# A change to a kernel

A Trainium2 kernel in raw Bass. Each change is traced through the code before it is run; then its result is given, and at the end why.

## The inputs

From the reference program:

~~~python
kernel_name = 'mk_gnn_ffn_d1_gnn_r8_36d904'
_drawn_inputs = setup_inputs
def setup_inputs(seed: int=0):
    np.random.seed(seed)
    _w = jnp.asarray
    def _rec_inputs():
        import jax
        import jax.numpy as jnp
        _gk = jax.random.key(seed)
        x = -0.0002117 + 1 * jax.random.normal(jax.random.fold_in(_gk, 1), (1250, 512), jnp.float32)
        src = jax.random.randint(jax.random.fold_in(_gk, 2), (40000,), 0, 1250, jnp.int32)
        dst = jax.random.randint(jax.random.fold_in(_gk, 3), (40000,), 0, 1250, jnp.int32)
        _o = jnp.argsort(dst, stable=True)
        src = src[_o]
        dst = dst[_o]
        return (x, src, dst)
    x, src, dst = _rec_inputs()
    def _L0_gnn_setup():
        import jax, jax.numpy as jnp
        import numpy as np
        N_NODES = 6250
        N_EDGES = 50000
        IN_DIM = 512
        OUT_DIM = 512
        key = jax.random.key(seed)
        k1, k2, k3, k4 = jax.random.split(key, 4)
        x = jax.random.normal(k1, (N_NODES, IN_DIM), dtype=jnp.float32)
        edge_index = jax.random.randint(k2, (2, N_EDGES), 0, N_NODES, dtype=jnp.int64)
        W = jax.random.normal(k3, (OUT_DIM, IN_DIM), dtype=jnp.float32) / np.sqrt(IN_DIM)
        b = jax.random.normal(k4, (OUT_DIM,), dtype=jnp.float32) * 0.01
        return {'x': x, 'edge_index': edge_index, 'W': W, 'b': b}
    _L0_gnn_all = _L0_gnn_setup()
    _L0_gnn_in = {k: v for k, v in _L0_gnn_all.items() if k in ('W', 'b')}
    del _L0_gnn_all
    def _L0_ffn_setup():
        import jax, jax.numpy as jnp
        import numpy as np
        B, T, D = (4, 1024, 512)
        E, F, CAP = (8, 256, 512)
        key = jax.random.key(seed)
        ks = jax.random.split(key, 6)
        s = 0.02
        return {'x': jax.random.normal(ks[0], (B, T, D), dtype=jnp.float32), 'Wr': jax.random.normal(ks[1], (D, E), dtype=jnp.float32) * s, 'W1': jax.random.normal(ks[2], (E, D, F), dtype=jnp.float32) * s, 'b1': jax.random.normal(ks[3], (E, F), dtype=jnp.float32) * s, 'W2': jax.random.normal(ks[4], (E, F, D), dtype=jnp.float32) * s, 'b2': jax.random.normal(ks[5], (E, D), dtype=jnp.float32) * s}
    _L0_ffn_all = _L0_ffn_setup()
    _L0_ffn_in = {k: v for k, v in _L0_ffn_all.items() if k in ('Wr', 'W1', 'b1', 'W2', 'b2')}
    del _L0_ffn_all
    return {'x': x, 'src': src, 'dst': dst, 'L0_gnn_W': _L0_gnn_in['W'], 'L0_gnn_b': _L0_gnn_in['b'], 'L0_ffn_Wr': _L0_ffn_in['Wr'], 'L0_ffn_W1': _L0_ffn_in['W1'], 'L0_ffn_b1': _L0_ffn_in['b1'], 'L0_ffn_W2': _L0_ffn_in['W2'], 'L0_ffn_b2': _L0_ffn_in['b2']}
def setup_inputs(seed=0):
    import zlib
    import numpy as np
    out = dict(_drawn_inputs(seed))
    spreads = {}
    factors = {'L0_gnn_b': 8.0,
     'L0_ffn_Wr': 8.0,
     'L0_ffn_W1': 8.0,
     'L0_ffn_b1': 52.506,
     'L0_ffn_W2': 8.0,
     'L0_ffn_b2': 64.0}
    for name, (base, spread) in spreads.items():
        noise = np.random.default_rng([zlib.crc32(name.encode()), seed]).standard_normal(out[name].shape)
        drawn = base * np.exp(spread * noise) if base else spread * noise
        out[name] = jnp.asarray(drawn.astype(out[name].dtype))
    for name, factor in factors.items():
        out[name] = (out[name] * factor).astype(out[name].dtype)
    return out
~~~

## The kernel

This version passes the check below. Parts that the changes do not touch are left out, as marked.

~~~python
from contextlib import ExitStack
import numpy as np
import concourse.bass as bass
from concourse import mybir
ALU = mybir.AluOpType
ACT = mybir.ActivationFunctionType
AX = mybir.AxisListType
F32 = mybir.dt.float32
F32R = mybir.dt.float32r
F16 = mybir.dt.float16
I32 = mybir.dt.int32
P = 128
EPS = 1e-5
ROUND = 12582912.0
def gnn_ffn(nc, x, src, dst, gnn_W, gnn_b, Wr, W1, b1, W2, b2, out):
    N, D = x.shape
    E = src.shape[0]
    NX, _, F = W1.shape
    KC = D // P
    FC = F // P
    TP = 125
    T = N // TP
    CAP = min(512, N)
    ROW = E // TP
    WIN = 10
    NW = N // WIN
    HC = 3
    SLOT = HC * P
    NCH = NW * HC
    NB = 5
    WB = NW // NB
    CB = WB * HC
    GW = 5
# ... lines 34 to 39 stand in the diff
    SPLIT = [(0, 120), (120, TP)]
    TG = [(0, 4), (4, 8), (8, 10)]
    assert T * TP == N and TP * ROW == E and NX * G16 == P and NW <= P and NB * WB == NW
    with ExitStack() as ctx:
        def sb(name, shape, dt):
            return ctx.enter_context(nc.sbuf_tensor(name, shape, dt))
        def sem(name):
            return ctx.enter_context(nc.semaphore(name))
        ident = sb("ident", [P, P], F32)
        ident16 = sb("ident16", [P, P], F16)
        ones = sb("ones", [P, P], F32)
        ones16 = sb("ones16", [P, P], F16)
        blk = sb("blk", [P, P], F32)
# ... lines 53 to 62 left out
        keyN = sb("keyN", [P, NCH + 1], F16)
        bn = sb("bn", [TP, T, 6], F32)
        mv = sb("mv", [TP, T, 2], F32)
        rstd = sb("rstd", [TP, 3, T], F32)
# ... lines 67 to 69 left out
        degp = sb("degp", [TP, T, NB * 2], F32)
        dis = sb("dis", [TP, 4, T], F32)
        tot = sb("tot", [TP, 2], F32)
        flag = sb("flag", [1, 2], I32)
        bn2 = sb("bn2", [TP, 2, 6], F32)
        mv2 = sb("mv2", [TP, T, 2], F32)
# ... lines 76 to 81 stand in the diff
        wtok = sb("wtok", [TP, T, NX], F32)
        inv_bc = sb("inv_bc", [TP, D], F32)
        onesr = sb("onesr", [1, P], F32R)
        brow = sb("brow", [1, 2, D], F32R)
        base = (nc.sbuf_base + 63) // 64 * 64
        plan = {}
        def at(name, shape, dt, off):
            size = int(np.prod(shape[1:])) * (2 if dt == F16 else 4)
            plan[name] = (off, off + size)
            return nc.alloc_sbuf_tensor_at(name, shape, dt, offset=base + off)
# ... lines 92 to 104 stand in the diff
        grow16 = at("grow16", [TP, ROW], F16, end("grow"))
        gd = at("gd", [NW, SLOT], I32, end("grow16"))
        gs = at("gs", [NW, SLOT], I32, end("gd"))
        ek = at("ek", [NW, 4, SLOT], F32, end("gs"))
        ek16 = at("ek16", [NW, 2, SLOT], F16, end("ek"))
# ... lines 110 to 119 stand in the diff
        iota_n = at("iota_n", [TP, N], F32, end("srcq_f"))
# ... lines 121 to 126 stand in the diff
        xn2 = at("xn2", [TP, 2, D], F32, end("XTl"))
        WrN = at("WrN", [P, KC, NX], F32, end("xn2"))
        Wrh = at("Wrh", [P, KC, NX, G16], F32R, end("WrN"))
        Wrl = at("Wrl", [P, KC, NX, G16], F32R, end("Wrh"))
        LG = at("LG", [P, N], F32, end("Wrl"))
# ... lines 132 to 135 left out
        W1h, W1l, W2h, W2l = [], [], [], []
        for n, off in enumerate((plan["HB"][0], plan["OHN"][0])):
            W1h.append(at(f"W1h{n}", [P, KC, F], F32R, off))
            W1l.append(at(f"W1l{n}", [P, KC, F], F32R, end(f"W1h{n}")))
# ... lines 140 to 151 stand in the diff
        TR = banks[0:2]
        psX = ctx.enter_context(nc.psum_tensor("psX", [P, 3, 512], F32))
        psY = ctx.enter_context(nc.psum_tensor("psY", [P, 2, 512], F32))
# ... lines 155 to 160 stand in the diff
        s_x = [sem(f"s_x{i}") for i in range(5)]
        s_W = sem("s_W")
# ... lines 163 to 169 left out
        s_grow = sem("s_grow")
        s_start = sem("s_start")
        s_gath = sem("s_gath")
        s_ek = sem("s_ek")
        s_kps = sem("s_kps")
# ... lines 175 to 181 left out
        s_std = sem("s_std")
        s_nmr = sem("s_nmr")
# ... lines 184 to 187 left out
        s_bc = sem("s_bc")
        s_bcv = sem("s_bcv")
# ... lines 190 to 192 left out
        s_blk = sem("s_blk")
        s_m = sem("s_m")
# ... lines 195 to 200 stand in the diff
        s_gend = sem("s_gend")
        s_tot = sem("s_tot")
# ... lines 203 to 215 left out
        s_res = sem("s_res")
# ... lines 217 to 231 left out
        s_lg = sem("s_lg")
        s_max = sem("s_max")
        s_exp = sem("s_exp")
        s_ind = sem("s_ind")
        s_m16 = sem("s_m16")
# ... lines 237 to 245 left out
        s_w1l = sem("s_w1l")
        s_w2l = sem("s_w2l")
        s_mm1 = sem("s_mm1")
        s_gelu = sem("s_gelu")
        s_hh = sem("s_hh")
        s_hl = sem("s_hl")
        s_mm2 = sem("s_mm2")
# ... lines 253 to 259 stand in the diff
        dst_v = dst.rearrange("(r c) -> r c", c=ROW)
        src_v = src.rearrange("(r c) -> r c", c=ROW)
        block = ctx.enter_context(nc.Block())
        @block.sync
        def _(sp):
# ... lines 265 to 270 stand in the diff
                sp.dma_start(src_e[a:b, :], src_v[a:b, :]).then_inc(s_src, 16)
            sp.dma_start(b1row[:], b1.rearrange("e (f p) -> (e f) p", p=P)).then_inc(s_b1, 16)
            sp.wait_ge(s_counts, 1)
            for i in range(5):
                for a, b in SPLIT:
                    sp.dma_start(X1[a:b, 2 * i:2 * i + 2, :], x_v[a:b, 2 * i:2 * i + 2, :]).then_inc(s_x1[i], 16)
                if i == 0:
                    sp.dma_start(WrN[:], Wr.rearrange("(c p) e -> p c e", p=P)).then_inc(s_Wr, 16)
            for e in range(NX):
                if e >= 2:
                    sp.wait_ge(s_w1l, e - 1)
# ... lines 282 to 297 left out
        def _(pool):
# ... lines 299 to 316 left out
            pool.memset(blk[:], 1.0).then_inc(s_blk, 1)
# ... lines 318 to 321 left out
            pool.affine_select(out=blk_v, in_=blk_v, compare_op=ALU.is_ge, fill=0.0, base=0,
                               pattern=[[-G16, NX], [0, G16]], channel_multiplier=1).then_inc(s_blk, 1)
# ... lines 324 to 329 stand in the diff
                pool.iota(iota_n[:], pattern=[[1, N]], base=0, channel_multiplier=0,
                          allow_small_or_imprecise_dtypes=True).then_inc(s_giota, 1)
            pool.wait_ge(s_counts, 1)
            pool.memset(b2z[:], 0.0).then_inc(s_b2z, 1)
            def low(to, full, high, done):
                pool.tensor_tensor(to, full, high.bitcast(F32), ALU.subtract).then_inc(done, 1)
            def low_w1(e):
                if e >= 2:
                    pool.wait_ge(s_mm1, NP * (e - 1))
# ... lines 339 to 361 left out
        def _(act):
# ... lines 363 to 365 left out
            for c in range(KC):
                if c:
                    act.wait_ge(s_ssq, c)
                act.activation(Wsq[:], Wn[:, c, :], ACT.Square, accum_out=wsc[:, 0, c:c + 1]).then_inc(s_ssq, 1)
            act.wait_ge(s_ssq, KC)
# ... lines 371 to 379 stand in the diff
                act.wait_ge(s_tr, c + 1)
                act.activation(WTh[:, c, :], TR[c % 2][:], ACT.Copy).then_inc(s_hi, 1)
            def high_x(t):
# ... lines 383 to 385 left out
                act.activation(XNh[:, t % 2, :, :].rearrange("p a c -> p (a c)"), TR[t % 2][:, 0:KC * TP],
                               ACT.Copy).then_inc(s_hi, 1)
# ... lines 388 to 409 stand in the diff
                    for q in range(T):
                        to = AT[0:TP, q, d0:d0 + (g1 - g0) * GW * WIN].rearrange("p (g w d) -> p g w d", w=GW, d=WIN)
                        last = act.activation(to, ps[:, q], ACT.Copy, accum_out=degp[:, q, 2 * b + k:2 * b + k + 1])
                    last.then_inc(s_at, 1)
            act.wait_ge(s_counts, 1)
            act.activation(dis[:, 2, :], dis[:, 1, :], ACT.Sqrt).then_inc(s_droot, 1)
            act.wait_ge(s_dis, 1)
            for t in range(T):
                act.activation(HDh[:, t, :], HB[:, t, :], ACT.Copy, scale=dis[:, 3, t:t + 1]).then_inc(s_hdh, 1)
            def high_w1(e):
                if e >= 2:
                    act.wait_ge(s_mm1, NP * (e - 1))
# ... lines 422 to 432 left out
            def root2(t):
                act.wait_ge(s_var2, t + 1)
                act.activation(rs2[:, 1, t:t + 1], rs2[:, 0, t:t + 1], ACT.Sqrt).then_inc(s_std2, 1)
# ... lines 436 to 441 left out
            def high_x2(t):
                act.wait_ge(s_tr2, t + 1)
# ... lines 444 to 461 stand in the diff
            act.wait_ge(s_b1c, 1)
            for e in range(NX):
                for i, (f, a, b) in enumerate(PIECES):
                    n = e * NP + i
                    act.wait_ge(s_mm1, n + 1)
# ... lines 467 to 470 left out
                    act.activation(HG[:, i % 2, 0:b - a], psX[:, i % 3, 0:b - a], ACT.Gelu,
                                   bias=b1col[:, e * FC + f:e * FC + f + 1]).then_inc(s_gelu, 1)
# ... lines 473 to 479 left out
        def _(dve):
            chain = [0]
            def link(ins):
                chain[0] += 1
                ins.then_inc(s_link, 1)
                dve.wait_ge(s_link, chain[0])
# ... lines 486 to 488 left out
            dve.tensor_scalar(diag16[:], ident16[0:TP, 0:TP], dst_e[:, 0:1], None, ALU.mult).then_inc(s_diag, 1)
            def stats(t):
                dve.wait_ge(s_x[t // 2], 32)
# ... lines 492 to 501 stand in the diff
                                         ALU.mult).then_inc(s_nmr, 1)
            dve.wait_ge(s_rowps, 1)
            dve.wait_ge(s_const, 3)
            link(dve.tensor_scalar(cmp16[0:TP, 0:TP], psS[0:TP, 0:TP], win0[0:TP, :], None, ALU.is_lt, ALU.add,
                                   accum_out=sm[0:TP, 0:1]))
            link(dve.tensor_scalar(sm[0:TP, 1:2], sm[0:TP, 0:1], -1.0, 0.0, ALU.add, ALU.max))
# ... lines 508 to 513 stand in the diff
                                   accum_out=sm[0:TP, 2:3]))
            link(dve.scalar_tensor_tensor(sm[0:TP, 3:4], sm[0:TP, 1:2], float(ROW), sm[0:TP, 2:3], ALU.mult, ALU.add))
            link(dve.tensor_scalar(sm[0:TP, 4:5], sm[0:TP, 3:4], float(E - SLOT), None, ALU.min))
            dve.tensor_copy(smi[0:NW, 1:2], sm[0:NW, 4:5]).then_inc(s_start, 1)
# ... lines 518 to 525 left out
            for c in range(KC):
                dve.tensor_scalar(Wn[:, c, :], Wn[:, c, :], wsc[:, 6, c:c + 1], None, ALU.mult).then_inc(s_wscale, 1)
            for c in range(KC):
# ... lines 529 to 537 stand in the diff
            link(dve.tensor_scalar(ek[:, 1, :], gs[:], 1.0 / TP, 0.5 / TP - 0.5, ALU.mult, ALU.add))
            link(dve.tensor_scalar(ek[:, 2, :], ek[:, 1, :], ROUND, -ROUND, ALU.add, ALU.add))
# ... lines 540 to 546 stand in the diff
            def low_x(t):
                dve.wait_ge(s_hi, KC + t + 1)
# ... lines 549 to 593 stand in the diff
            general = dve.value_load(flag[0:1, 0:1], min_val=0, max_val=1)
# ... lines 595 to 600 stand in the diff
                with dve.Fori(0, T) as q:
                    dve.wait_ge(s_gsrc, q + 1)
                    dve.wait_ge(s_gmm, q * (5 * ROW // 2) + 1)
                    dve.tensor_scalar(srcq_f[:], src_f[:], iota_n[:, bass.ds(q * TP, 1)], None,
                                      ALU.subtract).then_inc(s_gsrc, 1)
                    dve.wait_ge(s_gsrc, q + 2)
                    dve.tensor_copy(junk[:, 0:1], win0[:])
                    with dve.Fori(0, 5) as d:
                        with dve.Fori(0, ROW // 2) as c:
                            step = (q * 5 + d) * (ROW // 2) + c
                            dve.wait_ge(s_gmm, step + 1)
                            for k in range(2):
                                dve.tensor_scalar(ohs[:, k, 0:TP], iota_n[:, 0:TP], srcq_f[:, bass.ds(c * 2 + k, 1)],
                                                  None, ALU.is_equal)
                                last = dve.tensor_scalar(ohd[:, k, :], iota_n[:, bass.ds(d * DC, DC)],
# ... lines 616 to 627 left out
                for t in range(T):
                    own = AT2[0:TP, t, t * TP:(t + 1) * TP]
# ... lines 630 to 653 left out
            def low_x2(t):
                dve.wait_ge(s_hi2, t + 1)
                to = XTl[:, :, t * TP:(t + 1) * TP]
                dve.tensor_tensor(to, TR[t % 2][:, 0:KC * TP].rearrange("p (c n) -> p c n", c=KC),
                                  XTh[:, :, t * TP:(t + 1) * TP].bitcast(F32), ALU.subtract).then_inc(s_lo2, 1)
            for t in range(T):
# ... lines 660 to 664 left out
                dve.scalar_tensor_tensor(tmp, H[t % 2][0:TP, :], 0.0, inv_bc[:], ALU.max, ALU.mult).then_inc(s_res, 1)
                dve.wait_ge(s_res, t + 1)
                link(dve.scalar_tensor_tensor(X1[:, t, :], tmp, dis[:, 3, t:t + 1], X1[:, t, :], ALU.mult, ALU.add))
# ... lines 668 to 687 stand in the diff
            link(dve.tensor_scalar(lows[:, 0, 1:2], sel[:, 5:6], 1.0 / G16, None, ALU.mult))
            for r in range(ROUNDS):
# ... lines 690 to 703 stand in the diff
            dve.wait_ge(s_exp, 1)
            link(dve.tensor_tensor_scan(LG[:], CL[:], CL[:], 0.0, ALU.bypass, ALU.add))
            link(dve.scalar_tensor_tensor(LG[:], LG[:], sel[:, 8:9], CL[:], ALU.is_le, ALU.mult))
            link(dve.tensor_tensor(LG[:], LG[:], GE[:], ALU.add))
            link(dve.reciprocal(sel[:, 9:10], sel[:, 2:3]))
            dve.scalar_tensor_tensor(EX[:], EX[:], sel[:, 9:10], LG[:], ALU.mult, ALU.mult).then_inc(s_w, 1)
# ... lines 710 to 719 left out
            for e in range(NX):
                for t in range(T):
# ... lines 722 to 725 left out
                    dve.scalar_tensor_tensor(X1[:, t, :], O4[n % 4][0:TP, :], wtok[:, t, e:e + 1], X1[:, t, :],
                                             ALU.mult, ALU.add).then_inc(s_acc, 1)
        @block.tensor
        def _(pe):
            pe.wait_ge(s_diag, 1)
            pe.wait_ge(s_const, 1)
            pe.matmul(psS[0:TP, 0:TP], ones16[0:TP, 0:TP], diag16[:], start=True, stop=True).then_inc(s_rowps, 1)
            pe.wait_ge(s_gb, 16)
            pe.wait_ge(s_ident, 2)
# ... lines 735 to 740 stand in the diff
                    pe.wait_ge(s_wscale, o + 1)
                    last = pe.transpose(TR[c % 2][:, o * P:(o + 1) * P], Wn[:, o, c * P:(c + 1) * P], ident[:])
                last.then_inc(s_tr, 1)
            pe.wait_ge(s_wscale, KC + 1)
            pe.wait_ge(s_const, 3)
            for k in range(2):
                for c in range(KC):
                    last = pe.matmul(H[k][0:TP, c * P:(c + 1) * P], ones[:, 0:TP], dscale[:, k, c, :], start=True, stop=True)
            last.then_inc(s_bc, 1)
            def turn(t):
                pe.wait_ge(s_xn, t + 1)
                pe.wait_ge(s_lo, KC + t - 1)
                for c in range(KC):
                    last = pe.transpose(TR[t % 2][:, c * TP:(c + 1) * TP], HB[:, t, c * P:(c + 1) * P],
                                        ident[0:TP, 0:TP])
                last.then_inc(s_tr, 1)
            def project(t):
                pe.wait_ge(s_lo, KC + t + 1)
                if t < 2:
                    pe.wait_ge(s_bcv, 2)
                else:
                    pe.wait_ge(s_hb, t - 1)
                for n, (a, w) in enumerate(((XNh, WTh), (XNl, WTh), (XNh, WTl))):
                    for c in range(KC):
                        last = pe.matmul(H[t % 2][0:TP, :], a[:, t % 2, c, :], w[:, c, :],
                                         start=(n == 0 and c == 0), stop=False)
                for k in range(2):
                    last = pe.matmul(H[t % 2][0:TP, :], onesr[:, 0:TP], brow[:, k, :], start=False, stop=(k == 1))
# ... lines 769 to 780 stand in the diff
                    turn(t + 2)
            pe.wait_ge(s_m, TP)
# ... lines 783 to 789 stand in the diff
                    for g in range(g0, g1):
# ... lines 791 to 798 stand in the diff
            pe.wait_ge(s_flag, 1)
            general = pe.value_load(flag[0:1, 0:1], min_val=0, max_val=1)
            with pe.If(general):
                DC = N // 5
                pe.matmul(psS[0:1, 0:1], tot[:, 0:1], ones[0:TP, 0:1], start=True, stop=True).then_inc(s_gmm, 1)
                with pe.Fori(0, T) as q:
                    with pe.Fori(0, 5) as d:
# ... lines 806 to 812 left out
                        with pe.Fori(1, ROW // 2) as c:
                            pe.wait_ge(s_goh, group * (ROW // 2) + c + 1)
                            pe.matmul(psS[0:TP, 0:DC], ohs[:, 0, 0:TP], ohd[:, 0, :], start=False, stop=False,
                                      skip_group_check=True)
# ... lines 817 to 822 stand in the diff
                if t >= 2:
                    pe.wait_ge(s_res, t - 1)
                cols = slice(t * TP, (t + 1) * TP)
                for q in range(T):
                    for n, part in enumerate((HDh, HDl)):
                        if t == 0:
                            pe.wait_ge((s_hdh, s_hdl)[n], q + 1)
                        if q == T - 1 and n == 1:
                            with pe.If(general):
                                for q2 in range(T):
                                    for part2 in (HDh, HDl):
                                        pe.matmul(H[t % 2][0:TP, :], AT2[0:TP, q2, cols], part2[:, q2, :], start=False,
                                                  stop=False, skip_group_check=True)
                        last = pe.matmul(H[t % 2][0:TP, :], AT[0:TP, q, cols], part[:, q, :],
                                         start=(q == 0 and n == 0), stop=(q == T - 1 and n == 1))
                last.then_inc(s_agg, 1)
            def turn2(t):
                pe.wait_ge(s_xn2, t + 1)
                if t >= 2:
                    pe.wait_ge(s_lo2, t - 1)
                for c in range(KC):
                    last = pe.transpose(TR[t % 2][:, c * TP:(c + 1) * TP], xn2[:, t % 2, c * P:(c + 1) * P],
                                        ident[0:TP, 0:TP])
                last.then_inc(s_tr2, 1)
            def logits(g):
# ... lines 848 to 886 stand in the diff
                for t in range(T):
                    n = e * T + t
                    if n >= 4:
                        pe.wait_ge(s_acc, n - 3)
                    for k, (z, w) in enumerate(((Hh, W2h), (Hl, W2h), (Hh, W2l))):
                        for f in range(FC):
                            last = pe.matmul(O4[n % 4][0:TP, :], z[:, e % 2, f, t * TP:(t + 1) * TP],
# ... lines 894 to 901 stand in the diff
                    last = pe.transpose(O4[g][0:TP, (t - t0) * P:(t - t0 + 1) * P], EX[:, t * TP:(t + 1) * TP], ident[:])
                last.then_inc(s_wT, 1)
            pe.wait_ge(s_b2, 16)
            pe.wait_ge(s_wtok, 3)
            for t in range(T):
                if t >= 4:
                    pe.wait_ge(s_b2a, t - 3)
                pe.matmul(O4[t % 4][0:TP, :], EX[:, t * TP:(t + 1) * TP], b2z[:], start=True, stop=True).then_inc(s_b2p, 1)
            pe.wait_ge(s_b2a, T)
# ... lines 911 to 917 stand in the diff
    from concourse.bass_utils import run_bass_kernel_spmd as _run
# ... lines 919 to 927 left out
~~~

## The check

Each version is built for the chip and then run in the instruction-level simulator with its race detector on. The run must end, and the outputs must be finite and agree with the reference within bounds. A version can fail by a data race, a semaphore race, a deadlock, NaN or inf, wrong values, a read of memory that it has not written, or a refusal by the build. The simulator fills memory that was never written with NaN and refuses most reads of bytes that still belong to an earlier tile. The race detector takes semaphore waits and drains, with what follows from them, as order. Queue order serves between TensorE's matmuls and transposes, except in the row-tile case below; on another engine it does not order a compute instruction's write after an earlier compute instruction's read, whatever the distance. It also counts as data races, when nothing orders them, two engines on one PSUM bank and 32-partition quadrant, reads included; two matmuls from different row tiles of one tiling mode into one bank and quadrant; and two Pool instructions in which different Q7 cores both read or both write the same 16 partitions, the cores being counted from each operand's start partition. A wait on an engine's compute instruction covers its earlier compute instructions. Most reads of SBUF or PSUM bytes last written under another tensor's name are refused, padding included.

## Change 1, to the kernel above

~~~diff
--- before.py
+++ after.py
@@ -34,6 +34,8 @@
     KEYS = WIN + 2
     NK = T * WIN
     SETS = [(0, 3), (3, 5)]
+    NROOM = 272
+    NPARTS = [(0, 2 * CB), (2 * CB, NROOM), (NROOM, NCH)]
     HSCALE = 16384.0
     G16 = 16
     ROUNDS = 7
@@ -76,6 +78,7 @@
         rs2 = sb("rs2", [TP, 4, T], F32)
         b1row = sb("b1row", [NX * FC, P], F32)
         b1col = sb("b1col", [P, NX * FC], F32)
+        mx = sb("mx", [P, 8], F32)
         sel = sb("sel", [P, 16], F32)
         cnt = sb("cnt", [P, ROUNDS, 4], F32)
         lows = sb("lows", [P, ROUNDS + 1, 2], F32)
@@ -92,13 +95,15 @@
         def end(name):
             return (plan[name][1] + 63) // 64 * 64
         AT = at("AT", [P, T, N + 6], F16, 0)
-        HB = at("HB", [TP, T, D], F32, end("AT"))
-        XNh = at("XNh", [P, 2, KC, TP], F32R, end("HB"))
+        XNh = at("XNh", [P, 2, KC, TP], F32R, 0)
         XNl = at("XNl", [P, 2, KC, TP], F32R, end("XNh"))
         WTh = at("WTh", [P, KC, D], F32R, end("XNl"))
         WTl = at("WTl", [P, KC, D], F32R, end("WTh"))
-        OHM = at("OHM", [P, P, NCH], F16, end("WTl"))
-        OHN = at("OHN", [P, 2, NK, CB], F16, end("OHM"))
+        assert end("WTl") <= end("AT")
+        HB = at("HB", [TP, T, D], F32, end("AT"))
+        OHM = at("OHM", [P, P, NCH], F16, end("HB"))
+        OHN = at("OHN", [P, NK, NROOM], F16, end("OHM"))
+        room = nc.sbuf_usable_end - base
         Wn = at("Wn", [P, KC, D], F32, plan["OHN"][0])
         Wsq = at("Wsq", [P, D], F32, end("Wn"))
         grow = at("grow", [TP, ROW], I32, end("Wsq"))
@@ -110,10 +115,9 @@
         dscale = at("dscale", [P, 2, KC, P], F32, end("ek16"))
         cmp16 = at("cmp16", [TP, ROW], F16, end("dscale"))
         assert end("cmp16") <= end("OHN")
-        HDh = at("HDh", [TP, T, D], F16, plan["XNh"][0])
+        HDh = at("HDh", [TP, T, D], F16, plan["OHN"][0])
         HDl = at("HDl", [TP, T, D], F16, end("HDh"))
-        assert end("HDl") <= plan["OHM"][0]
-        AT2 = at("AT2", [P, T, N + 6], F16, plan["OHN"][0])
+        AT2 = at("AT2", [P, T, N + 6], F16, end("HDl"))
         dst_f = at("dst_f", [TP, ROW], F32, plan["OHM"][0])
         src_f = at("src_f", [TP, ROW], F32, end("dst_f"))
         srcq_f = at("srcq_f", [TP, ROW], F32, end("src_f"))
@@ -121,6 +125,7 @@
         ohs = at("ohs", [TP, 2, P], F16, end("iota_n"))
         ohd = at("ohd", [TP, 2, N // 5], F16, end("ohs"))
         atp = at("atp", [TP, N // 5], F32, end("ohd"))
+        assert end("AT2") <= room
         X1 = at("X1", [TP, T, D], F32, plan["OHM"][0])
         XTh = at("XTh", [P, KC, N], F32R, end("X1"))
         XTl = at("XTl", [P, KC, N], F32R, end("XTh"))
@@ -140,12 +145,12 @@
             W2h.append(at(f"W2h{n}", [P, FC, D], F32R, end(f"W1l{n}")))
             W2l.append(at(f"W2l{n}", [P, FC, D], F32R, end(f"W2h{n}")))
         Hh = at("Hh", [P, 2, FC, N], F32R, 0)
-        Hl = at("Hl", [P, 2, FC, N], F32R, plan["XNh"][0])
         HG = at("HG", [P, 2, 512], F32, end("W2l0"))
-        assert end("Hh") <= plan["HB"][0] and end("Hl") <= plan["OHM"][0] and end("HG") <= plan["XNh"][0]
-        EX = at("EX", [P, N], F32, end("W2l1"))
+        assert end("Hh") <= plan["HB"][0] and end("HG") <= plan["OHM"][0]
+        Hl = at("Hl", [P, 2, FC, N], F32R, end("W2l1"))
+        EX = at("EX", [P, N], F32, end("Hl"))
         GE = at("GE", [P, N], F32, end("EX"))
-        assert end("GE") <= end("OHN"), (end("GE"), end("OHN"))
+        assert end("GE") <= room
         CL = at("CL", [P, N], F32, end("Hh"))
         assert end("CL") <= plan["HB"][0]
         banks = [ctx.enter_context(nc.psum_tensor(f"bank{i}", [P, 512], F32)) for i in range(3)]
@@ -155,6 +160,7 @@
         H = [banks[2], psY[:, 0, :]]
         O4 = [banks[0], banks[1], banks[2], psY[:, 0, :]]
         psS = psY[:, 1, :]
+        LP = [psX[:, 2, :], psY[:, 0, :], banks[2]]
         psS16 = psS.bitcast(F16)
         AB = [psX, psY]
         s_dst = sem("s_dst")
@@ -195,6 +201,8 @@
         s_n = sem("s_n")
         s_set = sem("s_set")
         s_at = sem("s_at")
+        s_at2 = sem("s_at2")
+        s_own = sem("s_own")
         s_src = sem("s_src")
         s_gsrc = sem("s_gsrc")
         s_gp = sem("s_gp")
@@ -253,7 +261,8 @@
         s_acc = sem("s_acc")
         s_out = sem("s_out")
         sets = len(SETS)
-        PIECES = [(f, a, b) for f in range(FC) for a, b in ((0, 500), (500, 1000), (1000, N))]
+        PIECES = [(f, a, b) for a, b in ((0, 500), (500, 1000), (1000, N)) for f in range(FC)]
+        TURNS = {2: {7: 0}, 3: {9: 1}, 4: {}, 5: {4: 2}, 6: {7: 3}, 7: {9: 4}, 8: {11: 5}, 10: {6: 6}}
         NP = len(PIECES)
         x_v = x.rearrange("(t p) d -> p t d", p=TP)
         out_v = out.rearrange("(t p) d -> p t d", p=TP)
@@ -265,6 +274,8 @@
             for a, b in SPLIT:
                 sp.dma_start(dst_e[a:b, :], dst_v[a:b, :]).then_inc(s_dst, 16)
             for i in range(5):
+                if i == 1:
+                    sp.wait_ge(s_grow, 16)
                 for a, b in SPLIT:
                     sp.dma_start(HB[a:b, 2 * i:2 * i + 2, :], x_v[a:b, 2 * i:2 * i + 2, :]).then_inc(s_x[i], 16)
             for a, b in SPLIT:
@@ -324,6 +335,13 @@
             pool.wait_ge(s_blk, 3)
             pool.affine_select(out=blk_v, in_=blk_v, compare_op=ALU.is_ge, fill=0.0, base=G16 - 1,
                                pattern=[[G16, NX], [0, G16]], channel_multiplier=-1).then_inc(s_blk, 1)
+            for b in range(NB):
+                pool.wait_ge(s_at, min(2 * b + 2, 2 * NB - 1))
+                if b == NB - 1:
+                    pool.wait_ge(s_at2, 1)
+                for t in (2 * b, 2 * b + 1):
+                    own = AT[0:TP, t, t * TP:(t + 1) * TP]
+                    pool.tensor_tensor(own, own, ident16[0:TP, 0:TP], ALU.add).then_inc(s_own, 1)
             pool.wait_ge(s_flag, 1)
             general = pool.value_load(flag[0:1, 0:1], min_val=0, max_val=1)
             with pool.If(general):
@@ -371,9 +389,9 @@
             act.activation(wsc[:, 1, :], wsc[:, 0, :], ACT.Sqrt, scale=float(D)).then_inc(s_wroot, 1)
             def root(g):
                 act.wait_ge(s_var, g + 1)
-                act.activation(rstd[:, 1, 5 * g:5 * g + 5], rstd[:, 0, 5 * g:5 * g + 5], ACT.Sqrt).then_inc(s_std, 1)
+                act.activation(rstd[:, 1, 2 * g:2 * g + 2], rstd[:, 0, 2 * g:2 * g + 2], ACT.Sqrt).then_inc(s_std, 1)
             def norm(t):
-                act.wait_ge(s_nmr, t // 5 + 1)
+                act.wait_ge(s_nmr, t // 2 + 1)
                 act.activation(HB[:, t, :], HB[:, t, :], ACT.Identity, bias=nmr[:, t:t + 1],
                                scale=rstd[:, 2, t:t + 1]).then_inc(s_xn, 1)
             def high_w(c):
@@ -388,22 +406,25 @@
             def hidden(t):
                 act.wait_ge(s_h, t + 1)
                 act.activation(HB[:, t, :], H[t % 2][0:TP, :], ACT.Copy).then_inc(s_hb, 1)
-            root(0)
+            for g in range(3):
+                root(g)
             for c in range(KC):
                 high_w(c)
-            for t in range(3):
-                norm(t)
+            norm(0)
+            norm(1)
             for t in range(T):
                 high_x(t)
-                if t == 1:
-                    root(1)
-                if t + 3 < T:
-                    norm(t + 3)
+                if t + 2 < T:
+                    norm(t + 2)
+                if t < 2:
+                    root(t + 3)
                 if t >= 1:
                     hidden(t - 1)
             hidden(T - 1)
             for b in range(NB):
                 for k, (g0, g1) in enumerate(SETS):
+                    if 2 * b + k == 2 * NB - 2:
+                        continue
                     act.wait_ge(s_set, 2 * b + k + 1)
                     ps = AB[k][0:TP, :, 0:GW * NK].rearrange("p g (w q d) -> p q g w d", q=T, d=WIN)
                     d0 = (b * 5 + g0) * GW * WIN
@@ -444,18 +465,19 @@
                 act.activation(XTh[:, :, t * TP:(t + 1) * TP],
                                TR[t % 2][:, 0:KC * TP].rearrange("p (c n) -> p c n", c=KC), ACT.Copy).then_inc(s_hi2, 1)
             for t in range(T):
+                if t >= 2:
+                    high_x2(t - 2)
                 root2(t)
                 norm2(t)
                 if t == 4:
                     high_w1(0)
                 if t == 5:
                     high_w2(0)
-                if t >= 1:
-                    high_x2(t - 1)
+            high_x2(T - 2)
             high_x2(T - 1)
             for g, (t0, t1) in enumerate(TG):
                 act.wait_ge(s_lgp, g + 1)
-                act.activation(LG[:, t0 * TP:t1 * TP], psX[:, g, 0:(t1 - t0) * TP], ACT.Copy).then_inc(s_lg, 1)
+                act.activation(LG[:, t0 * TP:t1 * TP], LP[g][:, 0:(t1 - t0) * TP], ACT.Copy).then_inc(s_lg, 1)
             act.wait_ge(s_max, 1)
             act.activation(EX[:], LG[:], ACT.Exp, bias=sel[:, 1:2], accum_out=sel[:, 2:3]).then_inc(s_exp, 1)
             high_w1(1)
@@ -492,10 +514,10 @@
                 link(dve.bn_stats(bn[:, t, :], HB[:, t, :]))
                 link(dve.bn_aggr(mv[:, t, :], bn[:, t, :]))
             def variances(g):
-                a, b = 5 * g, 5 * g + 5
+                a, b = 2 * g, 2 * g + 2
                 dve.tensor_scalar(rstd[:, 0, a:b], mv[:, a:b, 1], EPS, None, ALU.add).then_inc(s_var, 1)
             def scales(g):
-                a, b = 5 * g, 5 * g + 5
+                a, b = 2 * g, 2 * g + 2
                 dve.wait_ge(s_std, g + 1)
                 link(dve.reciprocal(rstd[:, 2, a:b], rstd[:, 1, a:b]))
                 dve.scalar_tensor_tensor(nmr[:, a:b], mv[:, a:b, 0], -1.0, rstd[:, 2, a:b], ALU.mult,
@@ -508,6 +530,7 @@
             dve.tensor_copy(smi[0:TP, 0:1], sm[0:TP, 1:2]).then_inc(s_rr, 1)
             for t in range(2):
                 stats(t)
+            variances(0)
             dve.wait_ge(s_grow, 16)
             link(dve.tensor_copy(grow16[:], grow[:]))
             link(dve.tensor_scalar(cmp16[:], grow16[:], win0[0:TP, :], None, ALU.is_lt, ALU.add,
@@ -529,9 +552,13 @@
                 dve.tensor_scalar(dscale[:, 0, c, :], ident[:], wsc[:, 7, c:c + 1], None, ALU.mult)
                 last = dve.tensor_scalar(dscale[:, 1, c, :], ident[:], wsc[:, 5, c:c + 1], None, ALU.mult)
             last.then_inc(s_wscale, 1)
-            for t in range(2, 5):
-                stats(t)
-            variances(0)
+            def pair(g):
+                stats(2 * g)
+                stats(2 * g + 1)
+                variances(g)
+            pair(1)
+            scales(0)
+            pair(2)
             dve.wait_ge(s_gath, 32)
             link(dve.tensor_scalar(ek[:, 0, :], gd[:], win0[0:NW, :], None, ALU.subtract))
             link(dve.tensor_scalar(ek[:, 0, :], ek[:, 0, :], -1.0, float(WIN), ALU.max, ALU.min))
@@ -540,7 +567,6 @@
             dve.scalar_tensor_tensor(ek16[:, 0, :], ek[:, 2, :], -float(TP), gs[:], ALU.mult, ALU.add).then_inc(s_ek, 1)
             dve.scalar_tensor_tensor(ek16[:, 1, :], ek[:, 2, :], float(KEYS), ek[:, 0, :], ALU.mult,
                                      ALU.add).then_inc(s_ek, 1)
-            scales(0)
             def low_w(c):
                 dve.wait_ge(s_hi, c + 1)
                 dve.tensor_tensor(WTl[:, c, :], TR[c % 2][:], WTh[:, c, :].bitcast(F32), ALU.subtract).then_inc(s_lo, 1)
@@ -549,45 +575,56 @@
                 dve.tensor_tensor(XNl[:, t % 2, :, :].rearrange("p a c -> p (a c)"), TR[t % 2][:, 0:KC * TP],
                                   XNh[:, t % 2, :, :].rearrange("p a c -> p (a c)").bitcast(F32),
                                   ALU.subtract).then_inc(s_lo, 1)
-            for c in range(KC):
-                low_w(c)
-            dve.wait_ge(s_bc, 1)
-            dve.tensor_copy(onesr[:], ones[0:1, :])
-            link(dve.tensor_copy(brow[:, 0, :], H[0][0:1, :]))
-            dve.tensor_tensor(brow[:, 1, :], H[0][0:1, :], brow[:, 0, :].bitcast(F32), ALU.subtract).then_inc(s_bcv, 1)
-            dve.tensor_copy(inv_bc[:], H[1][0:TP, :]).then_inc(s_bcv, 1)
-            for t in range(5, T):
-                stats(t)
-            variances(1)
-            low_x(0)
+            def bias_row():
+                dve.wait_ge(s_bc, 1)
+                dve.tensor_copy(onesr[:], ones[0:1, :])
+                link(dve.tensor_copy(brow[:, 0, :], H[0][0:1, :]))
+                dve.tensor_tensor(brow[:, 1, :], H[0][0:1, :], brow[:, 0, :].bitcast(F32),
+                                  ALU.subtract).then_inc(s_bcv, 1)
+                dve.tensor_copy(inv_bc[:], H[1][0:TP, :]).then_inc(s_bcv, 1)
+            low_w(0)
+            low_w(1)
             dve.wait_ge(s_kps, 1)
             for k, to in ((0, keyM), (1, keyN)):
                 last = dve.tensor_copy(to[:, 0:NCH].rearrange("p (w h) -> p h w", h=HC),
                                        psS16[:, k * HC * (NW + 1):(k + 1) * HC * (NW + 1)].rearrange(
                                            "p (h w) -> p h w", h=HC)[:, :, 0:NW])
             link(last)
-            scales(1)
-            done = 1
+            between = {1: (low_w, 2), 4: (low_w, 3), 7: (low_x, 0), 8: (scales, 1), 9: (bias_row,), 12: (pair, 3),
+                       18: (low_x, 1), 20: (scales, 2), 26: (pair, 4), 30: (scales, 3), 36: (low_x, 2), 40: (scales, 4),
+                       54: (low_x, 3), 71: (low_x, 4), 88: (low_x, 5), 105: (low_x, 6), 122: (low_x, 7),
+                       TP + 26: (low_x, 8), TP + 53: (low_x, 9)}
+            def aside(j):
+                if j in between:
+                    step, *which = between[j]
+                    step(*which)
             for j in range(TP):
                 dve.tensor_scalar(OHM[:, j, :], keyM[:, 0:NCH], float(j), None, ALU.is_equal).then_inc(s_m, 1)
-                if j % 12 == 11 and done < T:
-                    low_x(done)
-                    done += 1
-            for b in range(NB):
-                if b >= 2:
-                    dve.wait_ge(s_set, 2 * b - 2)
+                aside(j)
+            for n0, n1 in NPARTS:
+                if n0 == NROOM:
+                    dve.wait_ge(s_set, 4)
                 for n in range(NK):
                     key = float(n // WIN * KEYS + n % WIN)
-                    last = dve.tensor_scalar(OHN[:, b % 2, n, :], keyN[:, b * CB:(b + 1) * CB], key, None, ALU.is_equal)
+                    last = dve.tensor_scalar(OHN[:, n, n0 % NROOM:(n1 - 1) % NROOM + 1], keyN[:, n0:n1], key, None,
+                                             ALU.is_equal)
+                    if n0 == 0:
+                        aside(TP + n)
                 last.then_inc(s_n, 1)
-            dve.wait_ge(s_at, 2 * NB)
+            dve.wait_ge(s_set, 2 * NB - 1)
+            ps = psX[0:TP, :, 0:GW * NK].rearrange("p g (w q d) -> p q g w d", q=T, d=WIN)
+            g0, g1 = SETS[0]
+            d0 = (NB - 1) * 5 * GW * WIN
+            for q in range(T):
+                to = AT[0:TP, q, d0:d0 + (g1 - g0) * GW * WIN].rearrange("p (g w d) -> p g w d", w=GW, d=WIN)
+                last = dve.tensor_scalar(to, ps[:, q], 1.0, None, ALU.mult, ALU.add,
+                                         accum_out=degp[:, q, 2 * NB - 2:2 * NB - 1])
+            last.then_inc(s_at2, 1)
+            dve.wait_ge(s_at2, 1)
+            dve.wait_ge(s_at, 2 * NB - 1)
             link(dve.tensor_reduce(dis[:, 0, :], degp[:], AX.X, ALU.add))
             dve.tensor_reduce(tot[:, 0:1], dis[:, 0, :], AX.X, ALU.add).then_inc(s_tot, 1)
             link(dve.tensor_scalar(dis[:, 1, :], dis[:, 0, :], 1.0, None, ALU.add))
-            for t in range(T):
-                own = AT[0:TP, t, t * TP:(t + 1) * TP]
-                last = dve.tensor_tensor(own, own, ident16[0:TP, 0:TP], ALU.add)
-            link(last)
             dve.wait_ge(s_totps, 1)
             dve.tensor_scalar(flag[:, 0:1], psS[0:1, 0:1], float(E), None, ALU.not_equal).then_inc(s_flag, 1)
             dve.wait_ge(s_flag, 1)
@@ -595,6 +632,7 @@
             with dve.If(general):
                 dve.wait_ge(s_src, 32)
                 dve.wait_ge(s_giota, 1)
+                dve.wait_ge(s_own, T)
                 dve.tensor_copy(dst_f[:], dst_e[:]).then_inc(s_gev, 1)
                 dve.tensor_copy(src_f[:], src_e[:]).then_inc(s_gsrc, 1)
                 DC = N // 5
@@ -668,20 +706,26 @@
                 link(dve.bn_stats(bn2[:, t % 2, :], X1[:, t, :]))
                 link(dve.bn_aggr(mv2[:, t, :], bn2[:, t % 2, :]))
                 dve.tensor_scalar(rs2[:, 0, t:t + 1], mv2[:, t, 1:2], EPS, None, ALU.add).then_inc(s_var2, 1)
+                if t >= 2:
+                    low_x2(t - 2)
                 dve.wait_ge(s_std2, t + 1)
                 link(dve.reciprocal(rs2[:, 2, t:t + 1], rs2[:, 1, t:t + 1]))
                 dve.scalar_tensor_tensor(rs2[:, 3, t:t + 1], mv2[:, t, 0:1], -1.0, rs2[:, 2, t:t + 1], ALU.mult,
                                          ALU.mult).then_inc(s_nmr2, 1)
-                if t >= 1:
-                    low_x2(t - 1)
+            low_x2(T - 2)
             low_x2(T - 1)
             dve.wait_ge(s_b1T, 1)
             dve.tensor_copy(b1col[:], psS[:, 256:256 + NX * FC]).then_inc(s_b1c, 1)
-            dve.wait_ge(s_lg, len(TG))
-            dve.tensor_reduce(sel[:, 0:1], LG[:], AX.X, ALU.max)
-            link(dve.tensor_reduce(lows[:, 0, 0:1], LG[:], AX.X, ALU.min))
+            for g, (t0, t1) in enumerate(TG):
+                dve.wait_ge(s_lg, g + 1)
+                cols = LG[:, t0 * TP:t1 * TP]
+                dve.tensor_reduce(mx[:, g:g + 1], cols, AX.X, ALU.max)
+                last = dve.tensor_reduce(mx[:, 4 + g:5 + g], cols, AX.X, ALU.min)
+            link(last)
+            dve.tensor_reduce(sel[:, 0:1], mx[:, 0:len(TG)], AX.X, ALU.max)
+            link(dve.tensor_reduce(lows[:, 0, 0:1], mx[:, 4:4 + len(TG)], AX.X, ALU.min))
             dve.tensor_scalar(sel[:, 1:2], sel[:, 0:1], -1.0, None, ALU.mult).then_inc(s_max, 1)
-            link(dve.tensor_tensor(sel[:, 3:4], sel[:, 0:1], lows[:, 0, 0:1], ALU.subtract))
+            dve.tensor_tensor(sel[:, 3:4], sel[:, 0:1], lows[:, 0, 0:1], ALU.subtract)
             link(dve.scalar_tensor_tensor(sel[:, 4:5], lows[:, 0, 0:1], -1.0, sel[:, 0:1], ALU.mult, ALU.max))
             link(dve.tensor_scalar(sel[:, 4:5], sel[:, 4:5], 1e-6, 1e-30, ALU.mult, ALU.add))
             link(dve.scalar_tensor_tensor(sel[:, 5:6], sel[:, 3:4], 1.001, sel[:, 4:5], ALU.mult, ALU.add))
@@ -690,14 +734,16 @@
                 link(dve.scalar_tensor_tensor(cnt[:, r, 0:1], jcol[:, 0:1], lows[:, r, 1:2], lows[:, r, 0:1], ALU.mult,
                                               ALU.add))
                 link(dve.tensor_scalar(GE[:], LG[:], cnt[:, r, 0:1], None, ALU.is_ge, ALU.add, accum_out=cnt[:, r, 1:2]))
-                dve.tensor_scalar(cnt[:, r, 2:3], cnt[:, r, 1:2], float(CAP), None, ALU.is_ge).then_inc(s_ind, 1)
+                dve.tensor_scalar(cnt[:, r, 2:3], cnt[:, r, 1:2], float(CAP), -1.0 / G16, ALU.is_ge,
+                                  ALU.add).then_inc(s_ind, 1)
+                link(dve.tensor_scalar(lows[:, r + 1, 1:2], lows[:, r, 1:2], 1.0 / G16, None, ALU.mult))
                 dve.wait_ge(s_m16, r + 1)
-                link(dve.tensor_scalar(cnt[:, r, 3:4], psS[:, 300 + r:301 + r], -1.0, None, ALU.add))
-                link(dve.tensor_scalar(lows[:, r + 1, 1:2], lows[:, r, 1:2], 1.0 / G16, None, ALU.mult))
-                link(dve.scalar_tensor_tensor(lows[:, r + 1, 0:1], cnt[:, r, 3:4], lows[:, r, 1:2], lows[:, r, 0:1],
-                                              ALU.mult, ALU.add))
+                link(dve.scalar_tensor_tensor(lows[:, r + 1, 0:1], psS[:, 300 + r:301 + r], lows[:, r, 1:2],
+                                              lows[:, r, 0:1], ALU.mult, ALU.add))
             low_t, step = lows[:, ROUNDS, 0:1], lows[:, ROUNDS - 1, 1:2]
-            link(dve.scalar_tensor_tensor(sel[:, 6:7], step, 2.0, low_t, ALU.mult, ALU.add))
+            link(dve.scalar_tensor_tensor(sel[:, 10:11], low_t, -1.0, low_t, ALU.mult, ALU.max))
+            link(dve.scalar_tensor_tensor(sel[:, 11:12], sel[:, 10:11], 1.2e-7, low_t, ALU.mult, ALU.add))
+            link(dve.scalar_tensor_tensor(sel[:, 6:7], step, 2.0, sel[:, 11:12], ALU.mult, ALU.add))
             link(dve.tensor_scalar(GE[:], LG[:], sel[:, 6:7], None, ALU.is_ge, ALU.add, accum_out=sel[:, 7:8]))
             link(dve.scalar_tensor_tensor(CL[:], LG[:], low_t, GE[:], ALU.is_ge, ALU.subtract))
             link(dve.tensor_scalar(sel[:, 8:9], sel[:, 7:8], -1.0, float(CAP), ALU.mult, ALU.add))
@@ -735,6 +781,14 @@
             pe.wait_ge(s_rr, 1)
             pe.transpose(psS[:, 256:256 + KC], gb4[:], ident[0:KC, 0:KC]).then_inc(s_gbT, 1)
             for c in range(KC):
+                if c == 2:
+                    pe.wait_ge(s_ek, 2)
+                    for k in range(2):
+                        for h in range(HC):
+                            to = (k * HC + h) * (NW + 1)
+                            last = pe.transpose(psS16[:, to:to + NW], ek16[:, k, h * P:(h + 1) * P],
+                                                ident16[0:NW, 0:NW])
+                    last.then_inc(s_kps, 1)
                 if c >= 2:
                     pe.wait_ge(s_lo, c - 1)
                 for o in range(KC):
@@ -769,12 +823,6 @@
                 last.then_inc(s_h, 1)
             turn(0)
             turn(1)
-            pe.wait_ge(s_ek, 2)
-            for k in range(2):
-                for h in range(HC):
-                    to = (k * HC + h) * (NW + 1)
-                    last = pe.transpose(psS16[:, to:to + NW], ek16[:, k, h * P:(h + 1) * P], ident16[0:NW, 0:NW])
-            last.then_inc(s_kps, 1)
             for t in range(T):
                 project(t)
                 if t + 2 < T:
@@ -783,7 +831,7 @@
             pe.wait_ge(s_pad, 1)
             pe.wait_ge(s_hb, T)
             for b in range(NB):
-                pe.wait_ge(s_n, b + 1)
+                pe.wait_ge(s_n, sum(n0 < (b + 1) * CB for n0, _ in NPARTS[:2]))
                 for k, (g0, g1) in enumerate(SETS):
                     if b:
                         pe.wait_ge(s_at, 2 * b - 1 + k)
@@ -791,8 +839,10 @@
                         for w in range(GW):
                             for h in range(HC):
                                 i = (g * GW + w) * HC + h
+                                if b * CB + i == NROOM:
+                                    pe.wait_ge(s_n, len(NPARTS))
                                 last = pe.matmul(AB[k][:, g - g0, w * NK:(w + 1) * NK], OHM[:, :, b * CB + i],
-                                                 OHN[:, b % 2, :, i], start=(h == 0), stop=(h == HC - 1))
+                                                 OHN[:, :, (b * CB + i) % NROOM], start=(h == 0), stop=(h == HC - 1))
                     last.then_inc(s_set, 1)
             pe.wait_ge(s_tot, 1)
             pe.matmul(psS[0:1, 0:1], tot[:, 0:1], ones[0:TP, 0:1], start=True, stop=True).then_inc(s_totps, 1)
@@ -817,6 +867,7 @@
                             pe.matmul(psS[0:TP, 0:DC], ohs[:, 1, 0:TP], ohd[:, 1, :], start=False, stop=False,
                                       skip_group_check=True).then_inc(s_gmm, 1)
             pe.wait_ge(s_counts, 1)
+            pe.wait_ge(s_own, T)
             pe.wait_ge(s_b1, 16)
             pe.transpose(psS[:, 256:256 + NX * FC], b1row[:], ident[0:NX * FC, 0:NX * FC]).then_inc(s_b1T, 1)
             def aggregate(t):
@@ -848,39 +899,47 @@
                 t0, t1 = TG[g]
                 pe.wait_ge(s_lo2, t1)
                 pe.wait_ge(s_wrs, 1)
+                if g:
+                    pe.wait_ge(s_res, T)
                 cols = slice(t0 * TP, t1 * TP)
                 for n, (w, a) in enumerate(((Wrh, XTh), (Wrl, XTh), (Wrh, XTl))):
                     for c in range(KC):
-                        last = pe.matmul(psX[:, g, 0:(t1 - t0) * TP], w[:, c, :, :].rearrange("p e j -> p (e j)"),
+                        last = pe.matmul(LP[g][:, 0:(t1 - t0) * TP], w[:, c, :, :].rearrange("p e j -> p (e j)"),
                                          a[:, c, cols], start=(n == 0 and c == 0), stop=(n == 2 and c == KC - 1))
                 last.then_inc(s_lgp, 1)
-            aggregate(0)
-            for t in range(1, T):
+            def hidden_piece(e, i, rounds=()):
+                f, a, b = PIECES[i]
+                n = e * NP + i
+                if n == 0:
+                    pe.wait_ge(s_w1l, 1)
+                elif n == 2:
+                    pe.wait_ge(s_lg, 1)
+                elif n >= 3:
+                    pe.wait_ge(s_gelu, n - 2)
+                for k, (w, z) in enumerate(((W1h, XTh), (W1l, XTh), (W1h, XTl))):
+                    for c in range(KC):
+                        last = pe.matmul(psX[:, i % 3, 0:b - a], w[e % 2][:, c, f * P:(f + 1) * P],
+                                         z[:, c, a:b], start=(k == 0 and c == 0), stop=(k == 2 and c == KC - 1))
+                        if (k * KC + c) in rounds:
+                            r = rounds[k * KC + c]
+                            pe.wait_ge(s_ind, r + 1)
+                            pe.matmul(psS[:, 300 + r:301 + r], blk[:], cnt[:, r, 2:3], start=True, stop=True
+                                      ).then_inc(s_m16, 1)
+                last.then_inc(s_mm1, 1)
+            def hidden_layer(e):
+                pe.wait_ge(s_w1l, e + 1)
+                for i in range(NP):
+                    hidden_piece(e, i)
+            for t in range(T):
                 aggregate(t)
-                turn2(t - 1)
-                if t == 6:
-                    logits(0)
+                if t >= 2:
+                    turn2(t - 2)
+            logits(0)
+            turn2(T - 2)
+            hidden_piece(0, 0)
             turn2(T - 1)
             logits(1)
             logits(2)
-            def hidden_layer(e, rounds):
-                pe.wait_ge(s_w1l, e + 1)
-                for i, (f, a, b) in enumerate(PIECES):
-                    n = e * NP + i
-                    if n >= 3:
-                        pe.wait_ge(s_gelu, n - 2)
-                    elif n == 0:
-                        pe.wait_ge(s_lg, len(TG))
-                    for k, (w, z) in enumerate(((W1h, XTh), (W1l, XTh), (W1h, XTl))):
-                        for c in range(KC):
-                            last = pe.matmul(psX[:, i % 3, 0:b - a], w[e % 2][:, c, f * P:(f + 1) * P],
-                                             z[:, c, a:b], start=(k == 0 and c == 0), stop=(k == 2 and c == KC - 1))
-                    last.then_inc(s_mm1, 1)
-                    if i < len(rounds):
-                        r = rounds[i]
-                        pe.wait_ge(s_ind, r + 1)
-                        pe.matmul(psS[:, 300 + r:301 + r], blk[:], cnt[:, r, 2:3], start=True, stop=True
-                                  ).then_inc(s_m16, 1)
             def output_layer(e):
                 pe.wait_ge(s_w2l, e + 1)
                 pe.wait_ge(s_hl, NP * (e + 1))
@@ -894,8 +953,10 @@
                                              w[e % 2][:, f, :], start=(k == 0 and f == 0), stop=(k == 2 and f == FC - 1))
                     last.then_inc(s_mm2, 1)
             pe.wait_ge(s_blk, 4)
-            hidden_layer(0, range(0, 4))
-            hidden_layer(1, range(4, ROUNDS))
+            for n in range(1, 2 * NP):
+                if n == NP:
+                    pe.wait_ge(s_w1l, 2)
+                hidden_piece(n // NP, n % NP, TURNS.get(n, {}))
             pe.wait_ge(s_w, 1)
             for g, (t0, t1) in enumerate(TG):
                 for t in range(t0, t1):
@@ -911,7 +972,7 @@
             for e in range(NX):
                 output_layer(e)
                 if e + 2 < NX:
-                    hidden_layer(e + 2, ())
+                    hidden_layer(e + 2)
 _INS = ['x', 'src', 'dst', 'L0_gnn_W', 'L0_gnn_b', 'L0_ffn_Wr', 'L0_ffn_W1', 'L0_ffn_b1', 'L0_ffn_W2', 'L0_ffn_b2']
 def kernel(**inputs):
     import concourse.bacc as _bacc
~~~

### Trace

1. The hunks in order.
- Constants: `NROOM = 272`, `NPARTS`; new `mx` of 32 bytes per partition.
- Layout: `XNh`..`WTl` move to offset 0 under `AT`; `OHM` follows `HB`; `OHN` becomes `[P, NK, NROOM]`; `HDh`, `HDl`, `AT2`, `Hl`, `EX`, `GE` sit in the `OHN` area.
- `LP` gives the logits the banks psX 2, psY 0 and banks[2]. New `s_at2`, `s_own`. `PIECES` is reordered; `TURNS` added.
- SP: x loads 1..4 wait for `s_grow`. Pool: the diagonal add moves here.
- ACT: roots and norms go in pairs, set 8 is skipped, `high_x2` is delayed.
- DVE: pairs, `between`, three OHN parts, set 8 evacuated, layer-2 order, min/max by group, rounds, threshold.
- PE: key transposes inside the W loop, new waits, delayed `turn2`, `hidden_piece`.

2. Space. N=1250, T=10, NW=125, NCH=375, CB=75, NK=100. Old: AT 25152 (padded), HB 20480, XN/WT to 70080, OHM 96000 to 166080, OHN 30000 to 196080. New: HB ends at 45632, OHM at 141632, OHN (54400) at 196032. That is 48 bytes less, against 32 more for `mx`; the total does not grow beyond rounding of the base. XN/WT end at 24448, below 25152. HG ends exactly at HB+20480, the start of OHM. Inside OHN: AT2 ends near +45600, GE near +46500. The asserts hold.

3. Does AT overwrite live XNh/WT bytes? ACT's first AT write waits `s_set`, and those matmuls follow every `project` on PE; ACT has also passed `hidden(T - 1)`, which waits `s_h`. DVE's AT write waits `s_set` 9, and Pool's waits `s_at`. Closed.

4. Does OHN overwrite Wn, ek16 or dscale in use? The first OHN write comes after all 125 OHM writes. Before it, `low_w(3)` at j=4 waits `s_hi` 4, hence `s_tr` 4 (Wn read); `bias_row` at j=9 waits `s_bc` (dscale read); `s_kps` covers ek16. Closed.

5. OHN as a ring. Parts are columns 0..149, 150..271, 272..374; the third lands in columns 0..102 (374 % 272 + 1 = 103). It waits `s_set` 4, so batches 0 and 1 (columns 0..149) are consumed. PE waits `s_n` 1, 1, 2, 2, 2 for b = 0..4. At b=3, i=47, 225+47=272, it waits `s_n` 3; b=4 follows that. DVE's `s_set` 4 needs only `s_n` 1, `s_m` 125 and earlier ACT copies, so there is no cycle. DVE writes columns disjoint from those PE reads at the time.

6. Set evacuation. ACT skips index 2*4+0=8, so `s_at` ends at 9. PE at b=4, k=0 waits 7 (index 6 emptied psX); at k=1 waits 8 (index 7 emptied psY). DVE waits `s_set` 9 and reads psX while PE writes psY and ACT later reads psY: different banks. DVE writes AT columns 1000..1149 and degp column 8; ACT writes 1150..1249 and column 9. `tensor_scalar` with one PSUM input, fp16 SBUF output and fp32 accumulator is legal on VectorE; the operands have three free dims, as the ACT copies had. `tensor_reduce` waits `s_at2` 1 and `s_at` 9. All degp columns are written.

7. Diagonal on Pool. Batch b covers columns 250b..250b+249, which is exactly tiles 2b and 2b+1. It waits `s_at` 2, 4, 6, 8, then 9 with `s_at2`. Operands are SBUF, starting at partition 0, and no bank of PSUM is touched, which the Trainium skill's PSUM page forbids to GpSimd. PE waits `s_own` 10 before `aggregate`; DVE waits it in the general branch. degp excludes the diagonal and `dis` adds 1.0 itself, so moving the add alters no degree.

8. Could the first phase deadlock? SP waits `s_grow`; `s_rr` precedes every stats call, and SP's printed part issues no grow load (its issuer is in lines left out). DVE: variances(0), pair(1), scales(0) needing root(0), pair(2), ek. PE's c=2 needs `s_ek` 2, which DVE gives before `low_w(0)`; ACT reaches `high_w` after root(2), given by pair(2). j=1: `low_w(2)` needs tr 3, which needs lo 1. j=7: `low_x(0)` needs turn(0), which needs lo 3 and xn 1. j=12: pair(3) frees root(3). j=18: `low_x(1)` needs `high_x(1)`, after root(3). j=26: pair(4) frees root(4). j=36: `low_x(2)` needs turn(2), after project(0) with `s_bcv` 2 from j=9. Middle: `low_x(4)` at j=71 needs hidden(2), hence `low_x(2)`. Last: `low_x(9)` at TP+53, with n up to 99, is reached in part 0. Groups of scales precede each norm that needs them, or the DVE step does not depend on that norm. No cycle.

9. Key transposes in psS: PE waits `s_ek` 2. The gbT reader is in left-out lines; if it is on DVE ahead of ek, that wait covers it. DVE reads keys after `s_kps`; the next psS writer among the sets waits `s_n`, which DVE gives later.

10. Layer 2. At t DVE runs `low_x2(t-2)`, needing `high_x2(t-2)`, which ACT runs before `root2(t)` and which needs turn2(t-2), issued after aggregate(t). aggregate(t) needs `s_res` t-1, from an earlier DVE trip. turn2(t-2) needs `s_lo2` t-3. The end handles 8 and 9 everywhere. `high_x2(t-2)` before `norm2(t)` also orders the reuse of xn2. No cycle.

11. Logits banks. g=0 uses psX 2, long emptied. g=1 and 2 use H banks, with `s_res` T proving DVE's last read. `hidden_piece(0,0)` writes psX 0 and reads columns 0..499, covered by `s_lo2` 4 in logits(0); piece 2 waits `s_lg` 1 for psX 2. Later use of banks[2] and psY 0 follows `s_w`, after exp, after the copies.

12. HDh, HDl, AT2 against W1h1, Hl, EX, GE: those writers follow `s_lgp` or `s_mm1`, PE events after every `aggregate`, whose operands are thereby read. Hh over AT: the same line.

13. n=2..10 carries r=0..6 in order, each once; n=4 and n=9 carry none. A round's matmul waits `s_ind` r+1; DVE gives r+1 only after the linked read of round r-1. psS is a bank apart from psX, so the open group survives. At n=8 the round follows index 11, and `last` still names the piece's matmul. Gelu waits at n≥3 need ACT after exp, which does not depend on rounds. blk sums sixteen (flag − 1/16), giving count−1, exact. DVE reads one PSUM operand. `s_w1l` 2 at n=6 comes from `high_w1(1)` through Pool's `low_w1(1)`, also after exp.

14. Selection. `mx` columns 0..2 and 4..6 are written and linked before the two reductions. sel columns 3, 10, 11 are written before use, the unlinked `sel[:, 3:4]` covered by the next link. The wider upper bound only adds rounding room. Values stand.

15. Nothing failing was found. The riskiest new access is the third OHN part over columns PE has read; `dve.wait_ge(s_set, 4)` closes it. What remains is in left-out lines (the psS reader, the waits inside `high_x`). The forecast is that the version passes.

Verdict before the run: it passes the check (chance of passing: 83 in 100).

### Result

The version passed the check.

## Why change 1 passed

A near version failed with a data race:

~~~text
PsumBankConflict: PSUM bank conflict (core 0): Activation READ(psX) and the earlier DVE READ(psX) both use PSUM bank 3, partitions 0-31, and nothing orders them: the earlier instruction is DVE instruction #519 and engine Activation is only synchronized with DVE instructions through #514.
[cut]
~~~

From that version to this one (the hunks that bear on the fault; one other is left out):

~~~diff
--- before.py
+++ after.py
@@ -34,5 +34,4 @@
     KEYS = WIN + 2
     NK = T * WIN
-    QA = 5
     SETS = [(0, 3), (3, 5)]
     NROOM = 272
@@ -425,8 +424,10 @@
             for b in range(NB):
                 for k, (g0, g1) in enumerate(SETS):
+                    if 2 * b + k == 2 * NB - 2:
+                        continue
                     act.wait_ge(s_set, 2 * b + k + 1)
                     ps = AB[k][0:TP, :, 0:GW * NK].rearrange("p g (w q d) -> p q g w d", q=T, d=WIN)
                     d0 = (b * 5 + g0) * GW * WIN
-                    for q in range(T if b < NB - 1 else QA):
+                    for q in range(T):
                         to = AT[0:TP, q, d0:d0 + (g1 - g0) * GW * WIN].rearrange("p (g w d) -> p g w d", w=GW, d=WIN)
                         last = act.activation(to, ps[:, q], ACT.Copy, accum_out=degp[:, q, 2 * b + k:2 * b + k + 1])
@@ -611,15 +612,15 @@
                         aside(TP + n)
                 last.then_inc(s_n, 1)
-            for k, (g0, g1) in enumerate(SETS):
-                dve.wait_ge(s_set, 2 * NB - 1 + k)
-                ps = AB[k][0:TP, :, 0:GW * NK].rearrange("p g (w q d) -> p q g w d", q=T, d=WIN)
-                d0 = ((NB - 1) * 5 + g0) * GW * WIN
-                for q in range(QA, T):
-                    to = AT[0:TP, q, d0:d0 + (g1 - g0) * GW * WIN].rearrange("p (g w d) -> p g w d", w=GW, d=WIN)
-                    last = dve.tensor_scalar(to, ps[:, q], 1.0, None, ALU.mult, ALU.add,
-                                             accum_out=degp[:, q, 2 * NB - 2 + k:2 * NB - 1 + k])
+            dve.wait_ge(s_set, 2 * NB - 1)
+            ps = psX[0:TP, :, 0:GW * NK].rearrange("p g (w q d) -> p q g w d", q=T, d=WIN)
+            g0, g1 = SETS[0]
+            d0 = (NB - 1) * 5 * GW * WIN
+            for q in range(T):
+                to = AT[0:TP, q, d0:d0 + (g1 - g0) * GW * WIN].rearrange("p (g w d) -> p g w d", w=GW, d=WIN)
+                last = dve.tensor_scalar(to, ps[:, q], 1.0, None, ALU.mult, ALU.add,
+                                         accum_out=degp[:, q, 2 * NB - 2:2 * NB - 1])
             last.then_inc(s_at2, 1)
             dve.wait_ge(s_at2, 1)
-            dve.wait_ge(s_at, 2 * NB)
+            dve.wait_ge(s_at, 2 * NB - 1)
             link(dve.tensor_reduce(dis[:, 0, :], degp[:], AX.X, ALU.add))
             dve.tensor_reduce(tot[:, 0:1], dis[:, 0, :], AX.X, ALU.add).then_inc(s_tot, 1)
~~~

The riskiest place is batch 4's evacuation, which is divided between two engines. In this version ACT skips that set with `if 2 * b + k == 2 * NB - 2: continue`. DVE alone reads that set from psX after `dve.wait_ge(s_set, 2 * NB - 1)`, for all ten `q`, while ACT's last set is index 9 in psY. psX covers banks 3 to 5 and psY banks 6 and 7, so no bank is shared. ACT's earlier psX read, index 6, is ordered before DVE's: PE waits `s_at` 7 before it refills psX, and DVE waits for that refill.

The near version split each of the two last sets by `q`. ACT took `range(T if b < NB - 1 else QA)` and DVE took `range(QA, T)`, both after the same `s_set` count and with no order between them. The message names exactly an ACT READ(psX) and an earlier DVE READ(psX) in bank 3, partitions 0-31; the likely pair is these two loops on the index 8 set. psY would have had the same overlap (not run to it).

The rule is that two engines may not be on one bank and quadrant unordered, reads included. The check and message state it, and the Trainium skill's PSUM page measured ScalarE and VectorE reads colliding.

On a chip. No chip run of this version is shown, and a pass in the simulator leaves that open.

The trace in hindsight. The forecast was right. Step 6 decided it: it placed ACT on psY and DVE on psX, "different banks", and recounts hold: `s_at` ends at 9, PE waits 7 and 8, AT columns 1000..1149 against 1150..1249. Also recounted: OHN ends at 196032 against 196080, the third part fills columns 0..102, and 225+47=272. Step 5's "needs only" leaves out `pe.wait_ge(s_pad, 1)`, whose increment is in left-out lines. Step 15 ranked the third OHN part as the riskiest access, while the near version failed at the evacuation of step 6. Step 8 (the grow load's issuer) and step 9 (the psS reader) rested on left-out lines, as the trace said. Step 13's "comes from `high_w1(1)`" was a guess too, since the lines that increment `s_w1l` are left out. The pass settles those doubts for the simulator only.

To carry over. When PSUM evacuation is shared between ScalarE and VectorE, check that work released by the same semaphore count is divided by bank and not by columns within a bank: two unordered reads of one bank and quadrant already conflict.
